# A change to a kernel

A Trainium2 kernel in raw Bass. Each change is traced through the code before it is run; then its result is given, and at the end why.

## The inputs

From the reference program:

~~~python
kernel_name = 'mk_flamingo_gated_d4_seqx_r4_4b5ea9'
~~~

The reference program's inputs, by name, type and shape:

~~~text
x: float32 [4, 512, 256]
ctx_1024: float32 [4, 64, 256]
mask_BxS_ff1: float32 [4, 512]
mask_BxS2_ik0: int32 [4, 64]
g_xattn: float32 [4]
g_ffn: float32 [4]
L0_xattn_Wf: float32 [256, 256]
L0_xattn_Wh: float32 [256, 256]
L0_xattn_b_att: float32 [256]
L0_xattn_v: float32 [256]
L0_xattn_W_ih0: float32 [1024, 512]
L0_xattn_W_hh0: float32 [1024, 256]
L0_xattn_b_ih0: float32 [1024]
L0_xattn_b_hh0: float32 [1024]
L0_xattn_W_ih1: float32 [1024, 256]
L0_xattn_W_hh1: float32 [1024, 256]
L0_xattn_b_ih1: float32 [1024]
L0_xattn_b_hh1: float32 [1024]
L0_ffn_w1: float32 [8, 256, 1024]
L0_ffn_b1: float32 [8, 1024]
L0_ffn_w2: float32 [8, 1024, 256]
L0_ffn_b2: float32 [8, 256]
L0_ffn_wr: float32 [256, 8]
L0_ffn_br: float32 [8]
L1_xattn_Wq_c: float32 [256, 256]
L1_xattn_bq_c: float32 [256]
L1_xattn_Wk_s: float32 [256, 256]
L1_xattn_bk_s: float32 [256]
L1_xattn_Wv_s: float32 [256, 256]
L1_xattn_bv_s: float32 [256]
L1_xattn_Wq_s: float32 [256, 256]
L1_xattn_bq_s: float32 [256]
L1_xattn_Wk_c: float32 [256, 256]
L1_xattn_bk_c: float32 [256]
L1_xattn_Wv_c: float32 [256, 256]
L1_xattn_bv_c: float32 [256]
L1_xattn_Wg: float32 [256, 512]
L1_xattn_bg: float32 [256]
L1_ffn_router_w: float32 [256, 8]
L1_ffn_w1: float32 [8, 256, 512]
L1_ffn_w3: float32 [8, 256, 512]
L1_ffn_w2: float32 [8, 512, 256]
L2_xattn_Ws: float32 [256, 256]
L2_xattn_W: float32 [256, 256]
L2_xattn_w: float32 [256, 1]
L2_xattn_b: float32 [1, 256]
L2_xattn_Wcw: float32 [1, 256]
L2_xattn_bcw: float32 [1]
L2_xattn_Wcb: float32 [1, 256]
L2_xattn_bcb: float32 [1]
L2_ffn_Wr: float32 [256, 8]
L2_ffn_br: float32 [8]
L2_ffn_W1: float32 [8, 256, 1024]
L2_ffn_b1: float32 [8, 1024]
L2_ffn_W2: float32 [8, 1024, 256]
L2_ffn_b2: float32 [8, 256]
L3_xattn_Wq: float32 [1024, 256]
L3_xattn_Wk: float32 [1024, 256]
L3_xattn_Wv: float32 [1024, 256]
L3_xattn_Wo: float32 [256, 1024]
L3_xattn_bo: float32 [256]
L3_ffn_rhs: float32 [256, 256]
~~~

## The kernel

This version passes the check below. Parts that the changes do not touch are left out, as marked.

~~~python
from contextlib import ExitStack
import concourse.bass as bass
from concourse import mybir
from concourse.alu_op_type import AluOpType as ALU
F32, BF16, F16, I32 = mybir.dt.float32, mybir.dt.bfloat16, mybir.dt.float16, mybir.dt.int32
ACT = mybir.ActivationFunctionType
AX = mybir.AxisListType
P = 128
B, S, C, D = 4, 512, 64, 256
N = B * S
K = D // P
E = 8
FW = 1024
FW1 = 512
HEADS, DH = 16, 64
INNER = HEADS * DH
NG = 4 * D // P
QT = S // P
# ... lines 19 to 42 left out
        self.sem, self.n = sem, len(steps)
        self.pos = {s: i + 1 for i, s in enumerate(steps)}
        assert len(self.pos) == self.n
    def after(self, step, it=0):
        return self.sem, it * self.n + (self.pos[step] + 1)
    def before(self, it):
        return self.sem, it * self.n + 1
def build(nc, dram, out):
    ctx = ExitStack()
    with ctx:
# ... lines 53 to 56 left out
        def line(name, *steps):
            every_line[name.rsplit("_", 1)[1]].append(Line(sem(name), steps))
            return every_line[name.rsplit("_", 1)[1]][-1]
# ... lines 60 to 76 left out
        tgf = sb("tgf", [P, 4])
        tgf_w = sb("tgf_w", [P, 4])
# ... lines 79 to 112 left out
            return (nb[:, :, :], sq[:, :, :], rstd[:, :]), \
                (cols(second, 0, (K, S)), cols(second, K * S, (K, S)), second[:, 2 * K * S:2 * K * S + S])
        def x_of(c):
            return xT[:, :, bass.ds(c * S, S)]
        def ln_pe(pe, L, it, bufs):
            for u in range(2):
                for k in range(K):
                    i = nc.tensor.matmul(bank[2 * u][:, :], mean_w, xT[:, k, bass.ds((2 * it + u) * S, S)], start=k == 0,
                                         stop=k == K - 1)
                i.then_inc(L["pe"].sem, 1)
            for u, (_, squares, _) in enumerate(bufs):
                pe.wait_ge(*L["act"].after(f"sq{u}", it))
                for k in range(K):
                    i = nc.tensor.matmul(bank[2 * u + 1][:, :], mean_w, squares[:, k, :], start=k == 0, stop=k == K - 1)
                i.then_inc(L["pe"].sem, 1)
        def ln_act(act, L, it, bufs):
            for u, (centered, squares, _) in enumerate(bufs):
                act.wait_ge(*L["dve"].after(f"cent{u}", it))
                nc.scalar.activation(squares, centered, ACT.Square).then_inc(L["act"].sem, 1)
            for u, (_, _, dev) in enumerate(bufs):
                act.wait_ge(*L["pe"].after(f"var{u}", it))
                nc.scalar.activation(dev, bank[2 * u + 1][:, :], ACT.Sqrt, bias=eps_col[:, :]).then_inc(L["act"].sem, 1)
        def ln_dve(dve, L, it, bufs, dst=None):
            dve.wait_ge(*L["dve"].before(it))
            for u, (centered, _, _) in enumerate(bufs):
                dve.wait_ge(*L["pe"].after(f"mean{u}", it))
                nc.vector.tensor_tensor(centered, x_of(2 * it + u), over(bank[2 * u][:, :], K),
                                        ALU.subtract).then_inc(L["dve"].sem, 1)
            for u, (centered, _, dev) in enumerate(bufs):
                dve.wait_ge(*L["act"].after(f"std{u}", it))
                nc.vector.reciprocal(dev, dev).then_inc(L["dve"].sem, 1)
                dve.wait_ge(*L["dve"].after(f"rstd{u}", it))
                nc.vector.tensor_tensor(dst(2 * it + u) if dst else centered, centered, over(dev, K),
                                        ALU.mult).then_inc(L["dve"].sem, 1)
        def ln_lines(name):
            return lines(name, pe=LN_PE, act=LN_ACT, dve=LN_DVE)
        def normed(c):
            return nT[:, :, bass.ds(c * S, S)]
        def lines(name, **steps):
            return {e: line(f"{name}_{e}", *steps[e]) for e in steps}
        def finished(eng, L, iters=1):
            for e in L:
                eng.wait_ge(*L[e].before(iters))
        in_small, in_ctx, in_x, in_rec, in_l1 = (sem(n) for n in ("in_small", "in_ctx", "in_x", "in_rec", "in_l1"))
        xp = cols(flat(big), 0, (2 * NG * B, S), F16)
        xp_hi, xp_lo = (cols(big[:, u, :], 0, (NG, B, S), F16) for u in range(2))
        ctxTq = sb("ctxTq", [P, K, 2 * P])
        w_x = cols(fn, 0, (K, 4 * D))
        w_f, w_h32 = cols(fn, 2048, (K, D)), cols(fn, 2560, (K, D))
        w_hh32, w_at32 = cols(fh, 0, (K, 4 * D)), cols(fh, 2048, (K, 4 * D))
        g32 = cols(fs, 0, (2, 4 * D))
        whh = cols(wflat, 0, (2, K, 4 * D), F16)
        gat = cols(wflat, 2048, (2, 2, 4 * D), F16)
        wh = cols(wflat, 4096, (2, K, D), F16)
        h_t, s_t = sb("h_t", [P, K, B]), sb("s_t", [P, K, B])
        ident16 = sb("ident16", [P, P], F16)
        GROUPS = dict(f=(2, 3), ig=(0, 1, 4, 5), o=(6, 7))
        SLOT = {g: n for n, g in enumerate(sum(GROUPS.values(), ()))}
        fproj = sb("fproj", [P, K, B * C])
        vrep = sb("vrep", [P, K, 32])
        b0 = sb("b0", [P, NG])
        b1 = sb("b1", [P, NG])
        hp = sb("hp", [P, K, 2 * B], F16)
        def setup_sp(sp):
            sp.dma_start(vec[:, :], dram["vec"]).then_inc(in_small, 16)
            sp.dma_start(cst[:, :], dram["cst"]).then_inc(in_small, 16)
            sp.dma_start(ctxT[:, :, :], dram["ctxT"]).then_inc(in_ctx, 16)
            sp.dma_start(ctxTq[:, :, :], dram["ctxTq"]).then_inc(in_ctx, 16)
            sp.dma_start(xT[:, :, :], dram["xT"]).then_inc(in_x, 16)
            for dst, n in ((w_f, "w_f"), (w_at32, "w_at"), (w_x, "w_x"), (w_hh32, "w_hh"), (w_h32, "w_h")):
                sp.dma_start(dst, dram[n]).then_inc(in_rec, 16)
# ... lines 184 to 190 stand in the diff
            for a in range(K):
                for k in range(K):
                    i = nc.tensor.matmul(bank[a][:, 0:B * C], w_f[:, k, a * P:(a + 1) * P], ctxT[:, k, :],
                                         start=k == 0, stop=k == K - 1)
                i.then_inc(SU["pe"].sem, 1)
            for j in range(2):
                for u in range(2):
                    for k in range(K):
                        i = nc.tensor.matmul(bank[2 + 2 * j + u][:, :], ctxTq[:, k, j * P:(j + 1) * P],
                                             w_at32[:, k, u * 512:(u + 1) * 512], start=k == 0, stop=k == K - 1)
                    i.then_inc(SU["pe"].sem, 1)
        def setup_act(act):
            act.wait_ge(in_small, 32)
            nc.scalar.activation(tgx[:, :], v_("gx", 0, 4), ACT.Tanh).then_inc(SU["act"].sem, 1)
            nc.scalar.activation(tgf[:, :], v_("gf", 0, 4), ACT.Tanh).then_inc(SU["act"].sem, 1)
            for a in range(K):
                act.wait_ge(*SU["pe"].after(f"fproj{a}"))
                nc.scalar.activation(fproj[:, a, :], bank[a][:, 0:B * C], ACT.Identity,
                                     bias=v_("b_att", a)).then_inc(SU["act"].sem, 1)
            for j in range(2):
                for u in range(2):
                    act.wait_ge(*SU["pe"].after(f"g{2 * j + u}"))
                    src, dst = bank[2 + 2 * j + u], g32[:, j, u * 512:(u + 1) * 512]
                    if u == 0:
                        i = nc.scalar.activation(dst, src[:, :], ACT.Copy, scale=GS / 2)
                    else:
                        nc.scalar.activation(dst[:, 0:256], src[:, 0:256], ACT.Copy, scale=GS)
                        i = nc.scalar.activation(dst[:, 256:512], src[:, 256:512], ACT.Copy, scale=GS / 2)
                    i.then_inc(SU["act"].sem, 1)
        def setup_dve(dve):
            L = SU["dve"]
            dve.wait_ge(in_small, 32)
            nc.vector.tensor_tensor(b0[:, :], v_("b_ih0", 0, NG), v_("b_hh0", 0, NG), ALU.add).then_inc(L.sem, 1)
            nc.vector.tensor_tensor(b1[:, :], v_("b_ih1", 0, NG), v_("b_hh1", 0, NG), ALU.add).then_inc(L.sem, 1)
            nc.vector.tensor_copy(vrep[:, :, :], bcast(v_("v", 0, K), 32)).then_inc(L.sem, 1)
            nc.vector.memset(hp[:, :, :], 0.0).then_inc(L.sem, 1)
            nc.vector.tensor_copy(ident16[:, :], ident).then_inc(L.sem, 1)
            dve.wait_ge(*L.after("b1"))
            for g0, g1, f in ((0, 4, GS / 2), (4, 6, GS), (6, 8, GS / 2)):
                nc.vector.tensor_scalar(b0[:, g0:g1], b0[:, g0:g1], f, None, ALU.mult).then_inc(L.sem, 1)
            nc.vector.tensor_scalar(b1[:, 0:4], b1[:, 0:4], 0.5, None, ALU.mult).then_inc(L.sem, 1)
            nc.vector.tensor_scalar(b1[:, 6:8], b1[:, 6:8], 0.5, None, ALU.mult).then_inc(L.sem, 1)
            dve.wait_ge(in_rec, 80)
            for g0, g1, f in ((0, 512, GS / HS / 2), (512, 768, GS / HS), (768, 1024, GS / HS / 2)):
# ... lines 235 to 250 stand in the diff
                nc.vector.tensor_scalar(v_(f"f{n}_b2", 0, E * K), v_(f"f{n}_b2", 0, E * K), WS, None,
                                        ALU.mult).then_inc(L.sem, 1)
# ... lines 253 to 258 stand in the diff
                   dve=(*LN_DVE, *(f"lo{u}{g}" for u, g in XG)))
        xbufs = ln_buffers(wflat[:, 2 * 2048 + 512:])
        def xproj_pe(pe):
            pe.wait_ge(in_x, 16)
            pe.wait_ge(in_small, 32)
            finished(pe, {"act": SU["act"]})
            with pe.Fori(0, B // 2) as it:
                ln_pe(pe, XP, it, xbufs)
                for n, (u, g) in enumerate(XG):
                    if g == 0:
                        pe.wait_ge(*XP["dve"].after(f"normed{u}", it))
                    if n >= 4:
                        pe.wait_ge(*XP["act"].after("x%d%d" % XG[n - 4], it))
                    for k in range(K):
                        i = nc.tensor.matmul(bank[4 + g % 4][:, :], w_x[:, k, g * P:(g + 1) * P], xbufs[u][0][:, k, :],
                                             start=k == 0, stop=k == K - 1)
                    i.then_inc(XP["pe"].sem, 1)
        def xp_out(xp_part, u, g, it):
            return xp_part[:, SLOT[g], bass.ds(2 * it + u, 1), :].rearrange("p a s -> p (a s)")
        def xproj_act(act):
            act.wait_ge(*SU["dve"].after("done"))
            with act.Fori(0, B // 2) as it:
                ln_act(act, XP, it, xbufs)
                for n, (u, g) in enumerate(XG):
                    if n >= 2:
                        act.wait_ge(*XP["dve"].after("lo%d%d" % XG[n - 2], it))
                    act.wait_ge(*XP["pe"].after(f"g{u}{g}", it))
                    for dst in (xp_out(xp_hi, u, g, it), fo[:, g % 2, :]):
                        nc.scalar.activation(dst, bank[4 + g % 4][:, :], ACT.Identity, bias=b0[:, g:g + 1],
                                             scale=GS if g in (4, 5) else GS / 2).then_inc(XP["act"].sem, 1)
        def xproj_dve(dve):
            dve.wait_ge(in_x, 16)
            with dve.Fori(0, B // 2) as it:
                ln_dve(dve, XP, it, xbufs)
                for u, g in XG:
                    dve.wait_ge(*XP["act"].after(f"x{u}{g}", it))
                    nc.vector.tensor_tensor(xp_out(xp_lo, u, g, it), fo[:, g % 2, :], xp_out(xp_hi, u, g, it),
                                            ALU.subtract).then_inc(XP["dve"].sem, 1)
        arg = sb("arg", [P, K, B * C])
        e = sb("e", [P, K, B * C])
        negmax = sb("negmax", [P, 1])
        ex = sb("ex", [P, C])
        den = sb("den", [P, 1])
        rden = sb("rden", [P, 1])
        exT = sb("exT", [P, 2, 32])
        al32 = sb("al32", [P, 2, B])
        al = sb("al", [P, 2, 2 * B], F16)
        t_f, t_o = sb("t_f", [P, K, B]), sb("t_o", [P, K, B])
        t_ig = sb("t_ig", [P, 2 * K, B])
        o1 = sb("o1", [P, K, B])
        fc = sb("fc", [P, K, B])
        ig = sb("ig", [P, K, B])
        tc = sb("tc", [P, K, B])
        query = [bank[0], bank[1]]
        score = bank[2]
        xp_t = sb("xp_t", [P, 2, NG, B], F16)
        GATE_OUT = {g: bank[3 + u][:, j * B:(j + 1) * B] for u, gs in enumerate(GROUPS.values()) for j, g in enumerate(gs)}
        R = lines("rec", pool=("xp", "hist_h", "hist_s"), pe=("query0", "query1", "scores", "gates_f", "gates_ig", "gates_o"),
                  act=("tanh0", "tanh1", "exp", "tanh_f", "tanh_ig", "tanh_o", "tanh_c"),
                  dve=("h_hi", "h", "h_lo", "arg0", "arg1", "negmax", "exT", "rden", "al_hi", "al32", "al_lo", "fc", "ig",
                       "s", "o1"))
        R_END = line("rec_end_pool", "hist_h", "hist_s")
        def rec_finished(eng):
            eng.wait_ge(*R["pe"].before(S))
            eng.wait_ge(*R["act"].before(S))
            eng.wait_ge(*R["dve"].after("h_lo", S))
            eng.wait_ge(*R_END.after("hist_s"))
        def gate_mm(g, w, moving, k, pairs):
            for part, lo in pairs:
                i = nc.tensor.matmul(GATE_OUT[g], w[:, part, k, g * P:(g + 1) * P], moving[:, k, lo * B:(lo + 1) * B],
# ... lines 329 to 335 stand in the diff
                for lo in range(2):
                    pe.wait_ge(*R["dve"].after("h_lo" if lo else "h_hi", t))
                    for a in range(K):
                        pairs = [(k, part) for k in range(K) for part in range(2 - lo)]
                        for n, (k, part) in enumerate(pairs):
                            i = nc.tensor.matmul(query[a][:, 0:B], wh[:, part, k, a * P:(a + 1) * P],
                                                 hp[:, k, lo * B:(lo + 1) * B], start=n + lo == 0,
                                                 stop=lo == 1 and n == len(pairs) - 1, skip_group_check=True)
                        if lo:
                            i.then_inc(R["pe"].sem, 1)
                pe.wait_ge(*R["pool"].after("xp", t))
                for u, gs in enumerate(GROUPS.values()):
                    for part in range(2):
                        nc.tensor.matmul(bank[3 + u][:, 0:len(gs) * B], ident16[:, :],
                                         xp_t[:, part, SLOT[gs[0]]:SLOT[gs[-1]] + 1, :].rearrange("p g b -> p (g b)"),
                                         start=part == 0, stop=False, skip_group_check=True)
                def state_part(gs):
                    for g in gs:
                        for k in range(K):
                            gate_mm(g, whh, hp, k, ((0, 0), (1, 0), (0, 1)))
                state_part(GROUPS["f"])
                for a in range(K):
                    pe.wait_ge(*R["act"].after(f"tanh{a}", t))
                    for b in range(B):
                        i = nc.tensor.matmul(score[32 * b:32 * b + 32, 0:C], vrep[:, a, :], e[:, a, b * C:(b + 1) * C],
                                             start=a == 0, stop=a == K - 1)
                i.then_inc(R["pe"].sem, 1)
                state_part(GROUPS["ig"])
                state_part(GROUPS["o"])
                fig = ("f", "ig")
                pe.wait_ge(*R["dve"].after("al_hi", t))
                for name in fig:
                    for g in GROUPS[name]:
                        for j in range(2):
                            gate_mm(g, gat, al, j, ((0, 0), (1, 0)))
                pe.wait_ge(*R["dve"].after("al_lo", t))
                for name in fig:
                    for g in GROUPS[name]:
                        for j in range(2):
                            i = gate_mm(g, gat, al, j, ((0, 1),))
                    i.then_inc(R["pe"].sem, 1)
                for g in GROUPS["o"]:
                    for j in range(2):
                        i = gate_mm(g, gat, al, j, ((0, 0), (1, 0), (0, 1)))
                i.then_inc(R["pe"].sem, 1)
        def remember(pool, L, t):
            pool.wait_ge(*R["dve"].after("h", t))
            for hist, src in ((hist_h, h_t), (hist_s, s_t)):
                nc.gpsimd.tensor_copy(hist[:, :, :, bass.ds(t, 1)].rearrange("p k b a -> p k (b a)"),
                                      src[:, :, :]).then_inc(L.sem, 1)
        def rec_pool(pool):
            pool.wait_ge(*XP["act"].before(B // 2))
            pool.wait_ge(*XP["dve"].before(B // 2))
            with pool.Fori(0, S) as t:
                pool.wait_ge(*R["dve"].after("h_hi", t))
                nc.gpsimd.tensor_copy(xp_t[:, :, :, :].rearrange("p u g b -> p (u g b)"),
                                      xp[:, :, bass.ds(t, 1)].rearrange("p c a -> p (c a)")).then_inc(R["pool"].sem, 1)
                remember(pool, R["pool"], t)
            remember(pool, R_END, S)
        def rec_act(act):
            nc.scalar.preload_act_table(ACT.Exp)
            with act.Fori(0, S) as t:
                for a in range(K):
                    act.wait_ge(*R["dve"].after(f"arg{a}", t))
                    nc.scalar.activation(e[:, a, :], arg[:, a, :], ACT.Tanh).then_inc(R["act"].sem, 1)
                act.wait_ge(*R["dve"].after("negmax", t))
                nc.scalar.activation(ex[:, :], score[:, 0:C], ACT.Exp, bias=negmax[:, :],
                                     accum_out=den[:, :]).then_inc(R["act"].sem, 1)
                for u, (name, dst) in enumerate((("f", t_f), ("ig", t_ig), ("o", t_o))):
                    act.wait_ge(*R["pe"].after(f"gates_{name}", t))
                    n = len(GROUPS[name])
                    nc.scalar.activation(dst[:, :, :].rearrange("p g b -> p (g b)"), bank[3 + u][:, 0:n * B], ACT.Tanh,
                                         scale=1 / GS).then_inc(R["act"].sem, 1)
                act.wait_ge(*R["dve"].after("s", t))
                nc.scalar.activation(tc[:, :, :], s_t[:, :, :], ACT.Tanh, scale=0.5).then_inc(R["act"].sem, 1)
        def rec_dve(dve):
            L = R["dve"]
            dve.wait_ge(*XP["act"].before(B // 2))
            dve.sem_inc(L.sem, 3)
            def attend(t):
                for a in range(K):
                    dve.wait_ge(*R["pe"].after(f"query{a}", t))
                    nc.vector.scalar_tensor_tensor(arg[:, a, :].rearrange("p (b n) -> p b n", b=B),
                                                   bcast(query[a][:, 0:B], C), 1 / GS,
                                                   fproj[:, a, :].rearrange("p (b n) -> p b n", b=B),
                                                   ALU.mult, ALU.add).then_inc(L.sem, 1)
                dve.wait_ge(*R["pe"].after("scores", t))
                nc.vector.tensor_reduce(negmax[:, :], score[:, 0:C], AX.X, ALU.max, negate=True).then_inc(L.sem, 1)
                dve.wait_ge(*R["act"].after("exp", t))
                nc.vector.transpose(exT[:, :, :].rearrange("p j c -> p (j c)"), ex[:, :]).then_inc(L.sem, 1)
                nc.vector.reciprocal(rden[:, :], den[:, :]).then_inc(L.sem, 1)
                dve.wait_ge(*L.after("rden", t))
                for dst in (al[:, :, 0:B], al32[:, :, :]):
                    nc.vector.scalar_tensor_tensor(dst, exT[:, :, 0:B], rden[:, 0:1], over(const("diag_b"), 2),
                                                   ALU.mult, ALU.mult).then_inc(L.sem, 1)
                dve.wait_ge(*L.after("al32", t))
                nc.vector.tensor_tensor(al[:, :, B:2 * B], al32[:, :, :], al[:, :, 0:B],
                                        ALU.subtract).then_inc(L.sem, 1)
            def cell(t):
                dve.wait_ge(*R["act"].after("tanh_f", t))
                nc.vector.scalar_tensor_tensor(fc[:, :, :], t_f[:, :, :], 1.0, s_t[:, :, :], ALU.add,
                                               ALU.mult).then_inc(L.sem, 1)
                dve.wait_ge(*R["act"].after("tanh_ig", t))
                nc.vector.scalar_tensor_tensor(ig[:, :, :], t_ig[:, 0:2, :], 1.0, t_ig[:, 2:4, :], ALU.add,
                                               ALU.mult).then_inc(L.sem, 1)
                dve.wait_ge(*R["pool"].after("hist_s", t))
                dve.wait_ge(*L.after("ig", t))
                nc.vector.scalar_tensor_tensor(s_t[:, :, :], fc[:, :, :], 0.5, ig[:, :, :], ALU.mult,
                                               ALU.add).then_inc(L.sem, 1)
                dve.wait_ge(*R["act"].after("tanh_o", t))
                nc.vector.tensor_scalar(o1[:, :, :], t_o[:, :, :], 1.0, HS / 2, ALU.add, ALU.mult).then_inc(L.sem, 1)
                dve.wait_ge(*L.after("o1", t))
                dve.wait_ge(*R["act"].after("tanh_c", t))
                for dst in (hp[:, :, 0:B], h_t[:, :, :]):
                    nc.vector.tensor_tensor(dst, o1[:, :, :], tc[:, :, :], ALU.mult).then_inc(L.sem, 1)
                dve.wait_ge(*L.after("h", t + 1))
                nc.vector.tensor_tensor(hp[:, :, B:2 * B], h_t[:, :, :], hp[:, :, 0:B],
                                        ALU.subtract).then_inc(L.sem, 1)
            attend(0)
            with dve.Fori(0, S - 1) as t:
                cell(t)
                attend(t + 1)
            cell(S - 1)
        w1s = cols(fn, 0, (K, 4 * D))
        w1b = cols(fn, 2048, (K, 4 * D))
# ... lines 461 to 464 left out
        L2 = lines("lstm2", pe=tuple(f"g{g}" for g in range(NG)), act=(*(f"t{g}" for g in range(NG)), "tanh_c"),
                   dve=("fc", "ig", "c", "h", "x0", "x1"))
        L2W = line("lstm2_w_dve", "sum", "half", "tgh")
        def lstm2_sp(sp):
            finished(sp, XP, B // 2)
            finished(sp, SU)
# ... lines 471 to 496 left out
        def lstm2_dve(dve):
# ... lines 498 to 501 left out
            dve.wait_ge(*SU["act"].after("tgx"))
# ... lines 503 to 543 left out
        def expert_layer(n, prev, prev_iters):
# ... lines 545 to 551 left out
            XL = dict(up=line(f"{X}_up_pe", *(f"{u}{f}" for f in range(FT) for u in (("gate", "up") if n == 1 else ("up",)))),
                      out=line(f"{X}_out_pe", "out0", "out1"),
                      act=line(f"{X}_act", *(f"{u}{f}" for f in range(FT) for u in (("silu",) if n == 1 else ("hi", "h")))),
                      hid=line(f"{X}_hid_dve", *(f"{u}{f}" for f in range(FT)
                                                 for u in (("h", "hi", "lo") if n == 1 else ("lo",)))),
                      gated=line(f"{X}_gated_dve", "gated0", "gated1"), add=line(f"{X}_add_dve", "x0", "x1"))
            SPLIT = line(f"{X}_split_pool", "hi", "scaled", "lo")
# ... lines 559 to 562 left out
            WN = (3 if n == 1 else 2) * K * F
# ... lines 564 to 568 left out
            def load_weights(sp, e, half):
                for dst, nm in zip(weights(wbuf[:, half, :]), names):
                    sp.dma_start(dst, dram[nm][bass.ds(e, 1)].rearrange("a p k f -> p (a k) f")).then_inc(in_w[half], 16)
# ... lines 572 to 576 left out
            def route_sp(sp):
                finished(sp, prev, prev_iters)
# ... lines 579 to 594 left out
            def experts_pool(pool):
                finished(pool, prev, prev_iters)
                def split(ep, half):
                    pool.wait_ge(in_w[half], (ep + 1) * 16 * len(names) + w_base)
                    w32, hi, lo = wbuf[:, half, 0:WN], w16[half][:, 0, :], w16[half][:, 1, :]
                    ws = ws_col[:, :].to_broadcast([P, WN])
                    nc.gpsimd.tensor_tensor(hi, w32, ws, ALU.mult).then_inc(SPLIT.sem, 1)
                    nc.gpsimd.tensor_tensor(w32, w32, ws, ALU.mult).then_inc(SPLIT.sem, 1)
                    pool.wait_ge(*SPLIT.after("scaled", ep * 2 + half))
                    nc.gpsimd.tensor_tensor(lo, w32, hi, ALU.subtract).then_inc(SPLIT.sem, 1)
# ... lines 605 to 610 left out
            def route_pe(pe):
                finished(pe, prev, prev_iters)
                pe.wait_ge(in_wr, 16 * (n + 1))
                with pe.Fori(0, B // 2) as it:
                    ln_pe(pe, LR, it, rbufs)
                    for u, (n32, _, _) in enumerate(rbufs):
# ... lines 617 to 627 left out
            def route_act(act):
                finished(act, prev, prev_iters)
                with act.Fori(0, B // 2) as it:
                    ln_act(act, LR, it, rbufs)
                    for u, (n32, _, _) in enumerate(rbufs):
# ... lines 633 to 644 left out
            def route_dve(dve):
                finished(dve, prev, prev_iters)
                with dve.Fori(0, B // 2) as it:
                    ln_dve(dve, LR, it, rbufs)
                    for u, (n32, _, _) in enumerate(rbufs):
                        dve.wait_ge(*LR["act"].after(f"n_hi{u}", it))
                        nc.vector.tensor_tensor(n16_of(1, it, u), n32, n16_of(0, it, u), ALU.subtract).then_inc(LR["dve"].sem, 1)
                        dve.wait_ge(*LR["pe"].after(f"logits{u}", it))
                        dst = lg[:, bass.ds((2 * it + u) * QT, QT), :]
                        src = bank[4 + u][:, 0:QT * E].rearrange("p (q e) -> p q e", e=E)
                        if n == 1:
                            i = nc.vector.tensor_copy(dst, src)
                        else:
                            i = nc.vector.tensor_tensor(dst, src, over(v_(f"f{n}_br", 0, E), QT), ALU.add)
# ... lines 659 to 662 left out
                if n != 1:
                    nc.vector.tensor_reduce(r0[:, :], lg[:, :, :], AX.X, ALU.max).then_inc(L.sem, 1)
                    dve.wait_ge(*L.after("max"))
                    nc.vector.tensor_tensor(lg[:, :, :], lg[:, :, :], bcast(r0[:, :], E), ALU.subtract).then_inc(L.sem, 1)
# ... lines 667 to 718 left out
                nc.vector.tensor_tensor(r1[:, :], r1[:, :], r0[:, :], ALU.subtract).then_inc(L.sem, 1)
# ... lines 720 to 732 left out
            def experts_pe(pe):
# ... lines 734 to 743 left out
                def down(f, half, it):
                    if f == 0:
                        pe.wait_ge(*XL["gated"].before(it))
                    pe.wait_ge(*XL["hid"].after(f"lo{f}", it))
# ... lines 748 to 753 left out
                def chunk(it, half, c, next_half, next_c):
                    for f in range(2, FT + 2):
                        if n == 1:
                            pe.wait_ge(*XL["hid"].after(f"hi{f - 2}", it))
# ... lines 758 to 762 left out
                def pair(ep, last):
                    for half in range(2):
# ... lines 765 to 769 left out
                        else:
                            pe.wait_ge(*SPLIT.after("lo", e + 1))
                            chunk(e * B + B - 1, half, B - 1, 1 - half, 0)
                pe.wait_ge(*SPLIT.after("lo", 0))
# ... lines 774 to 778 left out
            def experts_act(act):
# ... lines 780 to 782 left out
                with act.Fori(0, E) as ex_:
                    with act.Fori(0, B) as c:
                        it = ex_ * B + c
                        for f in range(FT):
# ... lines 787 to 791 left out
                            act.wait_ge(*(XL["hid"].after(f"lo{f - 2}", it) if f >= 2 else XL["hid"].before(it)))
# ... lines 793 to 795 left out
                            for dst in (hid16[:, 0, f, :], sq[:, f % 2, :]):
                                nc.scalar.activation(dst, ps, func, bias=b, scale=1 / WS).then_inc(XL["act"].sem, 1)
            def experts_dve(dve):
                dve.wait_ge(out_gate, 16 * (n + 1))
                def low(f, it):
                    hi, lo, h = hid16[:, 0, f, :], hid16[:, 1, f, :], sq[:, f % 2, :]
                    if n == 1:
                        dve.wait_ge(*XL["act"].after(f"silu{f}", it))
                        dve.wait_ge(*XL["up"].after(f"up{f}", it))
                        for dst in (h, hi):
                            nc.vector.scalar_tensor_tensor(dst, bank[UP_BANKS + f % UP_BANKS][:, :], 1 / WS, silu[:, f, :],
                                                           ALU.mult, ALU.mult).then_inc(XL["hid"].sem, 1)
                        dve.wait_ge(*XL["hid"].after(f"hi{f}", it))
                    else:
                        dve.wait_ge(*XL["act"].after(f"h{f}", it))
                    nc.vector.tensor_tensor(lo, h, hi, ALU.subtract).then_inc(XL["hid"].sem, 1)
# ... lines 812 to 825 left out
                def add(c, it):
                    for h in range(K):
                        dve.wait_ge(*XL["gated"].after(f"gated{h}", it))
                        xs = xT[:, h, bass.ds(c * S, S)]
                        nc.vector.scalar_tensor_tensor(xs, fo[:, h, :], tgf_w[:, n:n + 1], xs, ALU.mult,
# ... lines 831 to 884 left out
        def ln_all(eng, L, part, *dst):
            with eng.Fori(0, B // 2) as it:
                part(eng, L, it, abufs, *dst)
            finished(eng, L, B // 2)
# ... lines 889 to 892 left out
        def x1_pe(pe):
            finished(pe, F0, E * B)
# ... lines 895 to 897 left out
            def proj(dst, w, o, rhs):
                for k in range(K):
                    i = nc.tensor.matmul(dst, w_x1[:, w, k, o * P:(o + 1) * P], rhs[k], start=k == 0, stop=k == K - 1)
# ... lines 901 to 963 left out
        def x1_act(act):
            L = X1["act"]
            finished(act, F0, E * B)
            act.wait_ge(*X1C.before(1))
            ln_all(act, LN1, ln_act)
            with act.Fori(0, B) as c:
                nc.scalar.activation(nb[:, :, :], normed(c), ACT.Copy).then_inc(L.sem, 1)
                def evac(dst, ps, step, bias, scale=1.0, func=ACT.Identity):
                    act.wait_ge(*X1["pe"].after(step, c))
                    nc.scalar.activation(dst, ps, func, bias=bias, scale=scale).then_inc(L.sem, 1)
                def evac2(dst, b, step, bias):
                    act.wait_ge(*X1["pe"].after(step, c))
                    for o in range(K):
                        i = nc.scalar.activation(dst[:, o, :], bank[b][:, o * C:(o + 1) * C], ACT.Identity, bias=v_(bias, o))
# ... lines 978 to 1002 left out
        def x1_dve(dve):
            L = X1["dve"]
            finished(dve, F0, E * B)
# ... lines 1006 to 1008 left out
            with dve.Fori(0, B) as c:
# ... lines 1010 to 1018 left out
                nc.vector.tensor_tensor(s1, sc, bcast(mx1[:, :], C), ALU.subtract).then_inc(L.sem, 1)
# ... lines 1020 to 1036 left out
                nc.vector.tensor_tensor(mix, c2s, s2c, ALU.subtract).then_inc(L.sem, 1)
# ... lines 1038 to 1065 left out
        ws = sb("ws", [P, 2, QT])
# ... lines 1067 to 1069 left out
        X2 = lines("x2", pe=("feat0", "feat1", *(f"rho{t}" for t in range(C))), act=tuple(f"h{t}" for t in range(C)),
                   dve=WEIGHED)
        X2T = lines("x2_tail", pe=("rhoT", "bc0", "bc1"), act=("rhoT", "exp", "ws", "bs"),
# ... lines 1073 to 1075 left out
        TAIL_ACT = {1: "rhoT", 9: "exp", 22: "ws"}
# ... lines 1077 to 1084 left out
        def x2_load(sp):
            finished(sp, X1, B)
# ... lines 1087 to 1089 left out
        def x2_pe(pe):
            finished(pe, F1, E * B)
# ... lines 1092 to 1135 left out
        def x2_act(act):
            finished(act, F1, E * B)
# ... lines 1138 to 1146 left out
            def tail_step(step, c):
# ... lines 1148 to 1153 left out
                else:
                    act.wait_ge(*X2T["dve"].after("nb", c))
                    nc.scalar.activation(ws[:, 0, :], ws[:, 0, :], ACT.Tanh, bias=v_("bcw")).then_inc(X2T["act"].sem, 1)
                    nc.scalar.activation(ws[:, 1, :], ws[:, 1, :], ACT.Tanh, bias=v_("bcb")).then_inc(X2T["act"].sem, 1)
# ... lines 1158 to 1172 left out
        def x2_dve(dve):
            finished(dve, F1, E * B)
# ... lines 1175 to 1178 left out
            nc.vector.tensor_scalar(mask, mask, NEG, NEG, ALU.mult, ALU.subtract).then_inc(L.sem, 1)
# ... lines 1180 to 1188 left out
            def tail_step(step, c):
# ... lines 1190 to 1197 left out
                elif step == "shift":
                    dve.wait_ge(*L.after("mx", c))
                    nc.vector.tensor_tensor(rho, rho, bcast(mx1[:, :], C), ALU.subtract).then_inc(L.sem, 1)
# ... lines 1201 to 1209 left out
                elif step in ("sw", "sb"):
                    dve.wait_ge(*L.after("eb" if m else "ew", c))
                    nc.vector.tensor_reduce(ws[:, m, :], eu, AX.X, ALU.add).then_inc(L.sem, 1)
                elif step == "nw":
                    dve.wait_ge(*L.after("sb", c))
                    for i in range(2):
                        nc.vector.tensor_tensor(ws[:, i, :], ws[:, i, :], sum1[:, :], ALU.mult).then_inc(L.sem, 1)
                elif step == "diag":
                    dve.wait_ge(*X2T["act"].after("bs", c))
                    for n in range(2 * QT):
                        i = nc.vector.tensor_scalar(diag[:, n // QT, n % QT * P:(n % QT + 1) * P], ident,
                                                    ws[:, n // QT, n % QT:n % QT + 1], None, ALU.mult)
# ... lines 1222 to 1275 left out
        def staggered_names(first, second):
            return [f"{w}{q}" for ws, q in staggered(first, second) for w in ws]
# ... lines 1278 to 1291 left out
        def x3_load(sp):
            finished(sp, X2, B)
            finished(sp, X2T, B)
            for dst, n in ((w_q3, "x3_wq"), (w_k3, "x3_wk"), (w_v3, "x3_wv"), (w_o3, "x3_wo")):
                sp.dma_start(dst, dram[n]).then_inc(in_x3, 16)
        def x3_pe(pe):
            finished(pe, F2, E * B)
# ... lines 1299 to 1315 left out
            finished(pe, LN3, B // 2)
            finished(pe, {"act": KV3["act"]})
# ... lines 1318 to 1363 left out
        def x3_pool(pool):
            finished(pool, {"act": KV3["act"]})
# ... lines 1366 to 1369 left out
        def x3_act(act):
            finished(act, F2, E * B)
# ... lines 1372 to 1382 left out
            for b in range(B):
                act.wait_ge(*KV3["pe"].after(f"v{b}"))
                for u in range(2):
                    for g in range(2):
                        src = bank[4 + b % 2 * 2 + g][u * 64:(u + 1) * 64, :].rearrange("p (h d) -> p h d", d=2 * DH)
                        i = nc.scalar.activation(vbd[u * 64:(u + 1) * 64, b, 4 * g:4 * g + 4, u * DH:(u + 1) * DH],
                                                 src[:, :, u * DH:(u + 1) * DH], ACT.Copy)
# ... lines 1390 to 1417 left out
        def x3_dve(dve):
            finished(dve, F2, E * B)
# ... lines 1420 to 1426 left out
            def batch(c, u, ahead):
                dve.wait_ge(*X3["dve"].before(c))
                def shifted(q):
# ... lines 1430 to 1438 left out
                    for u in range(2):
                        i = nc.vector.tensor_tensor(p3[:, 8 * u:8 * u + 8, :], sc[u], bcast(mx[:, 8 * u:8 * u + 8], C), ALU.subtract)
# ... lines 1441 to 1475 left out
        F3 = lines("f3", pe=(*(f"x{i}" for i in range(T)), "rq", "rsb", *(f"q{i}" for i in range(T)), *(f"y{i}" for i in range(T))),
                   act=(*(f"x{i}" for i in range(T)), "std", *(f"q{i}" for i in range(T))),
                   dve=("identb", "rmax", "rs", "rinv", "rmul", "rround", "rclip", "rq", "rdiag0", "rdiag1", "rsb",
                        *(f"stats{i}" for i in range(T)), *(f"mv{i}" for i in range(T)),
                        "eps", "rstd", *(f"n{i}" for i in range(T)), "amax", "ls", "linv", *(f"mul{i}" for i in range(T)), "round", "clip",
                        *(f"{w}{i}" for i in range(T) for w in ("y", "x"))))
        def f3_sp(sp):
            finished(sp, F2, E * B)
# ... lines 1484 to 1488 left out
        def f3_pe(pe):
            finished(pe, X3, B)
# ... lines 1491 to 1521 left out
        def f3_act(act):
            finished(act, X3, B)
# ... lines 1524 to 1527 left out
            act.wait_ge(*F3["dve"].after("eps"))
# ... lines 1529 to 1534 left out
        def f3_dve(dve):
            finished(dve, X3, B)
# ... lines 1537 to 1549 left out
            nc.vector.tensor_scalar(rq32, rq32, ROUND, 127.0, ALU.subtract, ALU.min).then_inc(L.sem, 1)
# ... lines 1551 to 1553 left out
            nc.vector.tensor_copy(rq.rearrange("p k d -> p (k d)"), bank[4][:, 0:2 * P].bitcast(BF16)).then_inc(L.sem, 1)
            for k in range(K):
                nc.vector.tensor_scalar(rdiag[:, k * P:(k + 1) * P], ident, rs[:, k:k + 1], None, ALU.mult).then_inc(L.sem, 1)
            dve.wait_ge(*F3["pe"].after("rsb"))
            nc.vector.tensor_copy(rsb, bank[5][:, 0:D]).then_inc(L.sem, 1)
            for i in range(T):
                dve.wait_ge(*F3["act"].after(f"x{i}"))
                nc.vector.bn_stats(stats[:, i, :], xt[:, i, :]).then_inc(L.sem, 1)
            for i in range(T):
                dve.wait_ge(*L.after(f"stats{i}"))
                nc.vector.bn_aggr(mv[:, i, :], stats[:, i, :]).then_inc(L.sem, 1)
            dve.wait_ge(*L.after(f"mv{T - 1}"))
            nc.vector.tensor_scalar(std[:, :], mv[:, :, 1], EPS, None, ALU.add).then_inc(L.sem, 1)
            dve.wait_ge(*F3["act"].after("std"))
            nc.vector.reciprocal(std[:, :], std[:, :]).then_inc(L.sem, 1)
            dve.wait_ge(*L.after("rstd"))
            for i in range(T):
                nc.vector.tensor_scalar(xn[:, i, :], xt[:, i, :], mv[:, i, 0:1], std[:, i:i + 1], ALU.subtract,
                                        ALU.mult).then_inc(L.sem, 1)
            dve.wait_ge(*L.after(f"n{T - 1}"))
            nc.vector.tensor_reduce(ls[:, :], xn, AX.X, ALU.max, apply_absolute_value=True).then_inc(L.sem, 1)
            dve.wait_ge(*L.after("amax"))
            nc.vector.tensor_scalar(ls[:, :], ls[:, :], 1e-12, 1.0 / 127.0, ALU.max, ALU.mult).then_inc(L.sem, 1)
            dve.wait_ge(*L.after("ls"))
            nc.vector.reciprocal(linv[:, :], ls[:, :]).then_inc(L.sem, 1)
            dve.wait_ge(*L.after("linv"))
            for i in range(T):
                nc.vector.tensor_scalar(xn[:, i, :], xn[:, i, :], linv[:, i:i + 1], ROUND, ALU.mult, ALU.add).then_inc(L.sem, 1)
            dve.wait_ge(*L.after(f"mul{T - 1}"))
            nc.vector.tensor_scalar(xn, xn, ROUND, 127.0, ALU.subtract, ALU.min).then_inc(L.sem, 1)
            dve.wait_ge(*L.after("round"))
            nc.vector.tensor_scalar(q_tok, xn, -127.0, None, ALU.max).then_inc(L.sem, 1)
            for i in range(T):
                dve.wait_ge(*F3["pe"].after(f"y{i}"))
                nc.vector.scalar_tensor_tensor(yo[:, i, :], bank[i % 4][:, 0:D], ls[:, i:i + 1], rsb, ALU.mult,
                                               ALU.mult).then_inc(L.sem, 1)
                dve.wait_ge(*L.after(f"y{i}"))
                nc.vector.scalar_tensor_tensor(yo[:, i, :], yo[:, i, :], tgf[:, 3:4], xt[:, i, :], ALU.mult,
                                               ALU.add).then_inc(L.sem, 1)
        block = ctx.enter_context(nc.Block())
        @block.sync
        def _(sp):
            setup_sp(sp)
            lstm2_sp(sp)
            x1_load(sp)
            f0_route_sp(sp)
            f0_sp(sp)
            f1_route_sp(sp)
            x2_load(sp)
            f1_sp(sp)
            f2_route_sp(sp)
            x3_load(sp)
            f2_sp(sp)
            f3_sp(sp)
        @block.tensor
        def _(pe):
            opened(pe, "pe")
            setup_pe(pe)
            xproj_pe(pe)
            rec_pe(pe)
            lstm2_pe(pe)
            f0_route_pe(pe)
            f0_pe(pe)
            x1_pe(pe)
            f1_route_pe(pe)
            f1_pe(pe)
            x2_pe(pe)
            f2_route_pe(pe)
            f2_pe(pe)
            x3_pe(pe)
            f3_pe(pe)
# ... lines 1625 to 1630 stand in the diff
            f2_pool(pool)
            x3_pool(pool)
        @block.scalar
        def _(act):
            opened(act, "act")
            setup_act(act)
            xproj_act(act)
            rec_act(act)
            lstm2_act(act)
            f0_route_act(act)
            f0_act(act)
            x1_act(act)
            f1_route_act(act)
            f1_act(act)
            x2_act(act)
            f2_route_act(act)
            f2_act(act)
            x3_act(act)
            f3_act(act)
        @block.vector
        def _(dve):
            opened(dve, "dve")
            setup_dve(dve)
            xproj_dve(dve)
            rec_dve(dve)
            lstm2_dve(dve)
            f0_route_dve(dve)
            f0_dve(dve)
            x1_dve(dve)
            f1_route_dve(dve)
            f1_dve(dve)
            x2_dve(dve)
            f2_route_dve(dve)
            f2_dve(dve)
            x3_dve(dve)
            f3_dve(dve)
def feature_major(a):
    import numpy as np
    r, c = a.shape
    return np.ascontiguousarray(a.T.reshape(c // P, P, r).transpose(1, 0, 2))
def row_tiles(a):
    import numpy as np
    r, c = a.shape
    return np.ascontiguousarray(a.reshape(r // P, P, c).transpose(1, 0, 2))
def pack(inp):
    import numpy as np
    arr = {k: np.asarray(v) for k, v in inp.items()}
    def col(a):
        return a.reshape(-1, P).T
    def rep(a):
        return np.broadcast_to(a.reshape(1, -1), (P, a.size))
    x0, x1, x2, x3 = (f"L{i}_xattn_" for i in range(4))
    f0, f1, f2, f3 = (f"L{i}_ffn_" for i in range(4))
    vecs = dict(
        b_att=col(arr[x0 + "b_att"]), v=col(arr[x0 + "v"]),
        b_ih0=col(arr[x0 + "b_ih0"]), b_hh0=col(arr[x0 + "b_hh0"]),
        b_ih1=col(arr[x0 + "b_ih1"]), b_hh1=col(arr[x0 + "b_hh1"]),
        f0_b1=col(arr[f0 + "b1"]), f0_b2=col(arr[f0 + "b2"]), f0_br=rep(arr[f0 + "br"]),
        f2_b1=col(arr[f2 + "b1"]), f2_b2=col(arr[f2 + "b2"]), f2_br=rep(arr[f2 + "br"]),
        **{n: col(arr[x1 + n]) for n in ("bq_c", "bk_s", "bv_s", "bq_s", "bk_c", "bv_c", "bg")},
        ab=col(arr[x2 + "b"]), aw=col(arr[x2 + "w"]), wcw=col(arr[x2 + "Wcw"]), wcb=col(arr[x2 + "Wcb"]),
        bcw=rep(arr[x2 + "bcw"]), bcb=rep(arr[x2 + "bcb"]), bo=col(arr[x3 + "bo"]),
        gx=rep(arr["g_xattn"]), gf=rep(arr["g_ffn"]))
    vec = np.ascontiguousarray(np.concatenate([vecs[n] for n in VECS], axis=1))
    ident = np.eye(P, dtype=np.float32)
    p = np.arange(P)
    diag_b = (p[:, None] // 32 == np.arange(B)[None]).astype(np.float32)
    i, j = np.arange(E)[:, None], np.arange(E)[None]
    before, upto = ((j < i).astype(np.float32).reshape(1, -1), (j <= i).astype(np.float32).reshape(1, -1))
    pos = np.clip((np.arange(S) + 0.5) * (C / S) - 0.5, 0.0, C - 1)
    lo = np.floor(pos).astype(int)
    hi = np.minimum(lo + 1, C - 1)
    interp = np.zeros((P, S), np.float32)
    interp[lo, np.arange(S)] += (1.0 - (pos - lo)).astype(np.float32)
    interp[hi, np.arange(S)] += (pos - lo).astype(np.float32)
# ... lines 1706 to 1741 left out
~~~

## The check

Each version is built for the chip and then run in the instruction-level simulator with its race detector on. The run must end, and the outputs must be finite and agree with the reference within bounds. A version can fail by a data race, a semaphore race, a deadlock, NaN or inf, wrong values, a read of memory that it has not written, or a refusal by the build. The simulator fills memory that was never written with NaN and refuses most reads of bytes that still belong to an earlier tile. The race detector takes semaphore waits and drains, with what follows from them, as order. Queue order serves between TensorE's matmuls and transposes, except in the row-tile case below; on another engine it does not order a compute instruction's write after an earlier compute instruction's read, whatever the distance. It also counts as data races, when nothing orders them, two engines on one PSUM bank and 32-partition quadrant, reads included; two matmuls from different row tiles of one tiling mode into one bank and quadrant; and two Pool instructions in which different Q7 cores both read or both write the same 16 partitions, the cores being counted from each operand's start partition. A wait on an engine's compute instruction covers its earlier compute instructions. Most reads of SBUF or PSUM bytes last written under another tensor's name are refused, padding included.

## Change 1, to the kernel above

~~~diff
--- before.py
+++ after.py
@@ -184,7 +184,8 @@
         SU = lines("setup", pe=("fproj0", "fproj1", "g0", "g1", "g2", "g3"),
                    act=("tgx", "tgf", "fproj0", "fproj1", "g0", "g1", "g2", "g3"),
                    dve=("b0", "b1", "vrep", "zero_h", "ident16", "b0_ifo", "b0_g", "b0_o", "b1_half", "b1_half2", "half_hh",
-                        "half_h", *(f"{w}{i}" for w in ("whh", "wh", "gat") for i in range(3)), "zero_h_t", "tgf_w", "b2_0", "b2_2", "ws", "eps", "done"))
+                        "half_h", "zero_h_t", "tgf_w", "b2_0", "b2_2", "ws", "eps", "done"),
+                   pool=tuple(f"{w}_{i}" for w in ("whh", "wh", "gat") for i in ("hi", "rest", "lo")))
         def setup_pe(pe):
             pe.wait_ge(in_ctx, 32)
             pe.wait_ge(in_rec, 80)
@@ -235,16 +236,6 @@
                 i = nc.vector.tensor_scalar(w_hh32[:, :, g0:g1], w_hh32[:, :, g0:g1], f, None, ALU.mult)
             i.then_inc(L.sem, 1)
             nc.vector.tensor_scalar(w_h32, w_h32, GS / HS, None, ALU.mult).then_inc(L.sem, 1)
-            for n, src, dst in (("whh", w_hh32, whh), ("wh", w_h32, wh), ("gat", g32, gat)):
-                if n == "gat":
-                    dve.wait_ge(*SU["act"].after("g3"))
-                else:
-                    dve.wait_ge(*L.after("half_h"))
-                nc.vector.tensor_copy(dst[:, 0], src).then_inc(L.sem, 1)
-                dve.wait_ge(*L.after(f"{n}0"))
-                nc.vector.tensor_tensor(src, src, dst[:, 0], ALU.subtract).then_inc(L.sem, 1)
-                dve.wait_ge(*L.after(f"{n}1"))
-                nc.vector.tensor_copy(dst[:, 1], src).then_inc(L.sem, 1)
             nc.vector.memset(h_t[:, :, :], 0.0).then_inc(L.sem, 1)
             nc.vector.tensor_scalar(tgf_w[:, :], tgf[:, :], 1 / WS, None, ALU.mult).then_inc(L.sem, 1)
             for n in (0, 2):
@@ -253,6 +244,18 @@
             nc.vector.memset(ws_col[:, :], WS).then_inc(L.sem, 1)
             nc.vector.memset(eps_col[:, :], EPS).then_inc(L.sem, 1)
             nc.vector.memset(s_t[:, :, :], 0.0).then_inc(L.sem, 1)
+        def setup_pool(pool):
+            L = SU["pool"]
+            for n, src, dst in (("whh", w_hh32, whh), ("wh", w_h32, wh), ("gat", g32, gat)):
+                if n == "gat":
+                    pool.wait_ge(*SU["act"].after("g3"))
+                else:
+                    pool.wait_ge(*SU["dve"].after("half_h"))
+                nc.gpsimd.tensor_copy(dst[:, 0], src).then_inc(L.sem, 1)
+                pool.wait_ge(*L.after(f"{n}_hi"))
+                nc.gpsimd.tensor_tensor(src, src, dst[:, 0], ALU.subtract).then_inc(L.sem, 1)
+                pool.wait_ge(*L.after(f"{n}_rest"))
+                nc.gpsimd.tensor_copy(dst[:, 1], src).then_inc(L.sem, 1)
         XG = [(u, g) for u in range(2) for g in range(NG)]
         XP = lines("xproj", pe=(*LN_PE, *(f"g{u}{g}" for u, g in XG)),
                    act=(*LN_ACT, *(f"{w}{u}{g}" for u, g in XG for w in ("hi", "x"))),
@@ -329,7 +332,7 @@
                                      start=False, stop=False, skip_group_check=True)
             return i
         def rec_pe(pe):
-            finished(pe, {"dve": SU["dve"]})
+            finished(pe, {e: SU[e] for e in ("dve", "pool")})
             pe.wait_ge(*XP["act"].before(B // 2))
             pe.wait_ge(*XP["dve"].before(B // 2))
             with pe.Fori(0, S) as t:
@@ -1625,6 +1628,7 @@
         @block.gpsimd
         def _(pool):
             opened(pool, "pool")
+            setup_pool(pool)
             rec_pool(pool)
             f0_pool(pool)
             f1_pool(pool)
~~~

### Trace

1. The hunks in order.
 - SU: nine step names leave the DVE line, and a Pool line of nine steps (hi/rest/lo for whh, wh, gat) appears.
 - setup_dve: nine splitting instructions and their waits go. They touched w_hh32, w_h32, g32, whh, wh and gat.
 - setup_pool: the same nine operations run on GpSimd.
 - rec_pe: `finished` now covers the DVE and Pool setup lines.
 - Block: `setup_pool(pool)` runs before `rec_pool(pool)`.

2. Do the counts still match? The DVE line lost nine names and nine increments. "half_h" is followed by "zero_h_t" (the h_t memset), then tgf_w, b2_0, b2_2, ws, eps and "done" (the s_t memset). The Pool line has nine names and three increments in each of three trips. `after` gives pos + 1 and `before(1)` gives n + 1 = 10, so the base value is 1. `line("setup_pool")` is listed under the key "pool", which R's Pool line also uses, and `opened(pool, "pool")` precedes setup_pool. With base 1, whh_hi is 2, whh_rest 3, whh_lo 4, wh_hi 5, gat_rest 9 and gat_lo 10. The counts agree, and only Pool increments this line.

3. Are the inputs ready? For whh and wh, Pool waits on SU dve "half_h". That wait covers the earlier half_hh scaling on DVE, which itself followed `dve.wait_ge(in_rec, 80)`. For gat, Pool waits on SU act "g3", and the earlier Activation writes of g32 are covered by it. DVE touches none of the three sources afterwards. Producers are closed.

4. Are the operands legal on GpSimd? All are in SBUF: fp32 sources and fp16 destinations carved from wflat. The Trainium skill's GPSIMD page lists tensor_copy as a common operation and describes tensor_tensor there. The experts' split already subtracts an fp16 hi from fp32 on Pool. Shapes match: [P, K, 4D], [P, K, D], [P, 2, 4D]. Every operand starts at partition 0, so core k keeps to its own 16 partitions.

5. Is each split ordered inside itself? hi is copied and Pool waits for hi; the subtraction writes the source and Pool waits for rest; lo is copied. In the whh trip the waits are for 2 and 3, in the middle trip for 5 and 6, in the last for 8 and 9. Nothing waits on lo at once: whh_lo (4) is covered by the wait for wh_hi (5), and wh_lo (7) by the wait for gat_hi (8). After gat_lo (10), setup_pool has no wait. That read stays open on Pool's own queue.

6. Do the consumers wait? rec_pe needs SU pool at 10 before it reads whh, wh and gat. `finished(sp, SU)` in lstm2_sp takes in the new line too, so the later weight loads follow it. The fp16 areas in wflat are words 0 to 2048, 2048 to 4096 and 4096 to 4608, while xbufs start at 2 * 2048 + 512 = 4608. xproj therefore does not overwrite the split weights while Pool is still working.

7. What reuses the sources' bytes? The lines defining fn, fh and fs are left out. The sizes narrow it: w_hh32 and w_at32 fill 2 * 2048 = 4096 words of fh, which is nearly the K * B * (S + 1) = 4104 of hist_h, and g32 takes 2048 words of fs. The scratch `sq`, used as two 512-word rows, would hold only 1024. The names fh and fs beside hist_h and hist_s point to those histories as the storage. This is strong inference, not a printed definition.

8. Under that layout, is the first history write ordered after the splits? Before the change the chain was: gat2 on DVE precedes "done"; `act.wait_ge(*SU["dve"].after("done"))` opens xproj_act; `pool.wait_ge(*XP["act"].before(B // 2))` opens rec_pool. Now "done" says nothing of the g32 split. xproj_pe waits only for SU act, and neither xproj_act nor xproj_dve waits for SU pool.

9. Trip t = 0 of rec_pool. "h_hi" needs 2 and "h" needs 3 on R dve. The line starts at 1 and `dve.sem_inc(L.sem, 3)` makes it 4 after xproj's Activation line finishes. No recurrent matmul is needed, so the new rec_pe wait contributes nothing. Pool copies xp_t, then hist_h[..., 0], then hist_s[..., 0], with no wait on gat_lo. With K * B rows of S + 1 = 513 words, the hist_s write hits words 0, 513, 1026 and 1539 inside g32's 0 to 2047. The earlier read is `nc.gpsimd.tensor_copy(dst[:, 1], src)` for gat.

10. Does Pool queue order close this? By the check's terms, queue order on an engine other than TensorE does not order a write after an earlier read, at any distance. The GPSIMD page also says consecutive Pool instructions are no barrier between cores, though here each core stays on its own partitions. A counter-sign exists: the experts' split reads w32 for hi and then writes w32 in place with no wait. That is an identical pattern, whereas here a strided column crosses a contiguous read, so it does not settle this pair.

11. Are other history writes exposed? hist_h at t = 0 crosses w_hh32, whose last read was covered in step 5. At t = 1, "h" follows gates on TensorE, which waited for SU pool = 10. Trip 511 and R_END follow likewise. Only the first hist_s write is open.

12. Does the new line create a cycle? Pool waits on DVE and Activation setup, neither of which waits for Pool. TensorE reaches its Pool wait only after xproj. No deadlock arises. Values are unaltered if the engines keep program order.

13. Weighing: counts, producers, operands and TensorE consumers all close. The forecast is a data race between gat_lo's read of g32 and the first hist_s write, since moving the split broke the chain through "done". It is structural rather than timing-dependent if fs is hist_s; the hidden definition and the passing in-place split leave real doubt.

Verdict before the run: it fails with a data race (chance of passing: 36 in 100).

### Result

The version failed with a data race.

~~~text
RaceCondition: Single-core race (core 0)
READ(tgf) without proper synchronization with prior op WRITE(tgf) which is Activation instruction #2, but this READ is only synchronized with Activation instructions through #0.
Prior Instruction I-6398 : ACT Activation out=[dt.float32@tgf_set:[[4, 128], [1, 4]]] in=[dt.float32@vec_set+242:[[246, 128], [1, 4]], 0, 1, 0] func=ActivationFunctionType.Tanh  update:S[setup_act]++1
Current Instruction I-9170 : DVE TensorScalarPtr out=[dt.float32@tgf_w_set:[[4, 128], [1, 4]]] in=[dt.float32@tgf_set:[[4, 128], [1, 4]], 0.015625] op0=AluOpType.mult reverse0=False op1=AluOpType.bypass reverse1=False apply_transpose=False is_tensor_scalar_addr=False is_scalar_tensor_tensor=False is_tensor_tensor_scan=False negate_second_output=False  update:S[setup_dve]++1
~~~

## Trying a fix

The message says the DVE read of tgf for tgf_w is synchronised with Activation only through #0, while the Tanh that writes tgf is #2. setup_act increments first for tgx, then for tgf. In setup_dve the only Activation wait was `dve.wait_ge(*SU["act"].after("g3"))`, which also covered tgf; the change moved it to Pool. The repair must make DVE wait for tgf, position 2, hence count 3, right before the read; waiting for g3 would order more than needed. The same move lost the order from the gat_lo read of g32 through "done" to rec_pool. If fs is hist_s, as is likely, the first history copy overwrites g32 words with no wait on that read, so rec_pool must wait for the Pool setup line at 10.

~~~diff
--- before.py
+++ after.py
@@ -238,4 +238,5 @@
             nc.vector.tensor_scalar(w_h32, w_h32, GS / HS, None, ALU.mult).then_inc(L.sem, 1)
             nc.vector.memset(h_t[:, :, :], 0.0).then_inc(L.sem, 1)
+            dve.wait_ge(*SU["act"].after("tgf"))
             nc.vector.tensor_scalar(tgf_w[:, :], tgf[:, :], 1 / WS, None, ALU.mult).then_inc(L.sem, 1)
             for n in (0, 2):
@@ -388,4 +389,5 @@
                                       src[:, :, :]).then_inc(L.sem, 1)
         def rec_pool(pool):
+            finished(pool, {"pool": SU["pool"]})
             pool.wait_ge(*XP["act"].before(B // 2))
             pool.wait_ge(*XP["dve"].before(B // 2))
~~~

The wait for 3 on setup_act orders the tgf read after its Tanh, and the wait for 10 on setup_pool orders the history writes after the last g32 read. Neither adds an increment, so no count moves. setup_act reaches tgf after in_small alone, and Pool's splits depend only on setup work, so no cycle forms. The remaining risk is another order that the moved waits gave to a left-out reader or an aliased buffer. Chance of passing: 85 in 100.

The patched version passed the check.

The run confirms that the patched version passes the check (it was not run on a chip). The wait for "tgf" cures the reported fault. The wait in `rec_pool` was not tested alone, so its need is not proven; it rests on a guess at the left-out definition of fs. The cause says "the first history copy overwrites g32 words", but `remember` copies `hist_h` first; under that layout the `hist_s` copy would do it.

## Why change 1 failed

By the check's terms, a read on another engine needs semaphore waits, direct or through other engines, that order it after the write. Before the change the wait for "g3", the last step of its line, gave that cover, since a wait on an engine's compute instruction covers its earlier compute instructions.

A chip has no such order either: the Trainium skill's architecture page says engines run in parallel and synchronize only through semaphores. A stale `tgf` would give wrong expert gating. The `in_rec` wait probably makes that rare (not run).

The trace in hindsight. The outcome was reached by a wrong cause. The real fault lies where step 3 stopped: it traced the inputs of the moved operations, but not the DVE reads left behind. Step 8 saw that "done" no longer covers the g32 split, and still did not ask what the g3 wait covered for `tgf`.

Step 11 asks only about history writes, so its "Only the first hist_s write is open" does not reach the `tgf` read. The closing claim in step 13 that "counts, producers, operands and TensorE consumers all close" is false of producers for that pair. So is step 12's "Values are unaltered if the engines keep program order": program order on each engine does not keep DVE from reading `tgf` before ScalarE writes it.

Step 7 rested on left-out definitions. The fault that the trace forecast, gat_lo against the first hist_s write, is not reported by the first run. The patched version adds `finished(pool, {"pool": SU["pool"]})` at that place, so whether it would also fail stays unsettled.

To carry over. When a block moves to another engine, list each wait and each increment it takes along. Check every later read or write left on the old engine for an earlier access that only that wait covered, and every other engine for an order that it had through the old engine.
